# A change to a kernel

A Trainium2 kernel in Tile. Each change is traced through the code before it is run; then its result is given, and at the end why.

## The inputs

From the reference program:

~~~python
kernel_name = 'mk_gnn_ffn_d1_gnn_r32_d85fd0'
~~~

The reference program's inputs, by name, type and shape:

~~~text
x: float32 [625, 512]
src: int32 [10625]
dst: int32 [10625]
edge_type_8: int32 [10625]
L0_gnn_W_self: float32 [512, 512]
L0_gnn_b_self: float32 [512]
L0_gnn_W_rel: float32 [16, 512, 512]
L0_gnn_b_rel: float32 [16, 512]
L0_ffn_router_w: float32 [16, 512]
L0_ffn_gate_w: float32 [16, 512, 1024]
L0_ffn_up_w: float32 [16, 512, 1024]
L0_ffn_down_w: float32 [16, 1024, 512]
~~~

## The kernel

This version passes the check below. Parts that the changes do not touch are left out, as marked.

~~~python
from contextlib import ExitStack
from itertools import chain
import concourse.bass as bass
import concourse.tile as tile
from concourse import mybir
from concourse.bass import ds, ts
from concourse._compat import with_exitstack
F32 = mybir.dt.float32
BF16 = mybir.dt.bfloat16
F16 = mybir.dt.float16
I32 = mybir.dt.int32
U32 = mybir.dt.uint32
AF = mybir.ActivationFunctionType
ALU = mybir.AluOpType
AX = mybir.AxisListType
ET = mybir.EngineType
P = 128
N = 625
NT = 5
NP = NT * P
E = 10625
EC = 84
EP = EC * P
D = 512
KD = D // P
R = 8
NX = 16
F = 1024
KF = F // P
EPS = 1e-5
NCH = EC + NT - 1
HP = P // 2
SMALL, WIDE = 5, 9
ORDER = [14, 0, 5, 6, 1, 7, 8, 2, 9, 10, 3, 11, 12, 13, 4]
SCOL = WIDE + 1
NBS = SCOL + 1 + SMALL
NOV = (2 * N) // P + SMALL
NB = NBS + NOV
SG = 6
CG = 4
AWAY = 4096.0
@with_exitstack
def kernel_body(
    ctx: ExitStack,
    tc: tile.TileContext,
# ... lines 46 to 58 left out
):
    nc = tc.nc
    PSUM = bass.MemoryType.PSUM
    dram = ctx.enter_context(tc.tile_pool(name="dram", bufs=1, space=bass.MemoryType.DRAM))
    const = ctx.enter_context(tc.tile_pool(name="const", bufs=1))
    act = ctx.enter_context(tc.tile_pool(name="act", bufs=1))
    small = ctx.enter_context(tc.tile_pool(name="small", bufs=2))
    wts = ctx.enter_context(tc.tile_pool(name="wts", bufs=2))
    h_tab = [dram.tile([R * NP, D], F32, name=f"h_tab{d}") for d in range(2)]
    hn_rows = dram.tile([NP, D], F32, name="hn_rows")
    xs = act.tile([P, NT, D], F32, name="xs")
    for j in range(NT):
        nc.sync.dma_start(xs[:, j, :], x[ts(j, P), :])
    src_i = const.tile([P, EC], I32, name="src_i")
    dst_i = const.tile([P, EC], I32, name="dst_i")
    rel_i = const.tile([P, EC], I32, name="rel_i")
# ... lines 75 to 77 left out
    rw = const.tile([P, KD, NX], F32, name="rw")
    nc.scalar.dma_start(rw, router_w.rearrange("(k p) e -> p k e", p=P))
    diff = const.tile([P, P], I32, name="diff")
    nc.gpsimd.iota(diff, pattern=[[1, P]], base=0, channel_multiplier=-1)
    ident = const.tile([P, P], F32, name="ident")
    nc.vector.tensor_scalar(ident, diff, 0.0, None, op0=ALU.is_equal)
    before = const.tile([P, P], BF16, name="before")
    nc.vector.tensor_scalar(before, diff, 0.0, None, op0=ALU.is_gt)
    ones = const.tile([P, P], BF16, name="ones")
    nc.vector.memset(ones, 1.0)
    count_i = const.tile([P, P], I32, name="count_i")
    nc.gpsimd.iota(count_i, pattern=[[1, P]], base=0, channel_multiplier=0)
    count_f = const.tile([P, P], F32, name="count_f")
    nc.vector.tensor_copy(count_f, count_i)
    count_h = const.tile([P, P], F16, name="count_h")
    nc.vector.tensor_copy(count_h, count_i)
    zeros = const.tile([P, D], F32, name="zeros")
    nc.vector.memset(zeros, 0.0)
    def layernorm(o):
        mv = small.tile([P, NT, 2], F32, name="mv")
        for j in range(NT):
            st = small.tile([P, 6], F32, name="st")
            nc.vector.bn_stats(st, xs[:, j, :])
            nc.vector.bn_aggr(mv[:, j, :], st)
        var = small.tile([P, NT], F32, name="var")
        nc.vector.tensor_scalar(var, mv[:, :, 1], EPS, None, op0=ALU.add)
        root = small.tile([P, NT], F32, name="root")
        nc.scalar.activation(root, var, AF.Sqrt)
        r0 = small.tile([P, NT], F32, name="r0")
        nc.vector.reciprocal(r0, root)
        t0 = small.tile([P, NT], F32, name="t0")
# ... lines 109 to 111 left out
        r1 = small.tile([P, NT], F32, name="r1")
        nc.vector.tensor_tensor(r1, r0, t0, ALU.mult)
        for j in range(NT):
            nc.vector.tensor_scalar(
                o[:, j, :], xs[:, j, :], mv[:, j, 0:1], r1[:, j : j + 1],
                op0=ALU.subtract, op1=ALU.mult,
            )
    def load_expert(e):
        wg = wts.tile([P, KD, F], F32, name="wg")
        wu = wts.tile([P, KD, F], F32, name="wu")
        wd = wts.tile([P, KF, D], F32, name="wd")
        for t, w in ((wg, gate_w), (wu, up_w), (wd, down_w)):
            s = w[e] if isinstance(e, int) else w[ds(e, 1)].rearrange("o k f -> (o k) f")
            nc.sync.dma_start(t, s.rearrange("(k p) f -> p k f", p=P))
        return wg, wu, wd
    agg = act.tile([P, NT * D], F32, name="agg")
    with ExitStack() as gnn:
        gw = gnn.enter_context(tc.tile_pool(name="gw", bufs=2))
        gact = gnn.enter_context(tc.tile_pool(name="gact", bufs=1))
        gsort = gnn.enter_context(tc.tile_pool(name="gsort", bufs=2))
        goh = gnn.enter_context(tc.tile_pool(name="goh", bufs=3))
        gin = gnn.enter_context(tc.tile_pool(name="gin", bufs=9))
        pt = gnn.enter_context(tc.tile_pool(name="pt", bufs=2, space=PSUM))
        ph = gnn.enter_context(tc.tile_pool(name="ph", bufs=3, space=PSUM))
        pm = gnn.enter_context(tc.tile_pool(name="pm", bufs=2, space=PSUM))
        pslot = gnn.enter_context(tc.tile_pool(name="pslot", bufs=1, space=PSUM))
        def load_w(w, b):
            wt = gw.tile([P, KD, D], F32, name="wt")
            nc.sync.dma_start(wt, w.rearrange("(k p) o -> p k o", p=P))
            bt = gw.tile([P, D], F32, name="bt")
            nc.sync.dma_start(bt, b[None, :].to_broadcast([P, D]))
            return wt, bt
        ws, bs = load_w(w_self, b_self)
        xn = agg.rearrange("p (j d) -> p j d", j=NT)
        layernorm(xn)
        xT = gact.tile([P, KD, NP], F32, name="xT")
        for j in range(NT):
            pT = pt.tile([P, KD, P], F32, name="pT")
            for k in range(KD):
                nc.tensor.transpose(pT[:, k, :], xn[:, j, ts(k, P)], ident)
            nc.scalar.copy(xT[:, :, ts(j, P)], pT)
        def linear(wt, j):
            o = ph.tile([P, D], F32, name="o")
            for k in range(KD):
                nc.tensor.matmul(o, xT[:, k, ts(j, P)], wt[:, k, :], start=(k == 0), stop=(k == KD - 1))
            return o
        for j in range(NT):
            nc.vector.tensor_tensor(agg[:, ts(j, D)], linear(ws, j), bs, ALU.add)
        def relation(d, r):
            wt, bt = load_w(w_rel[d * R + r], b_rel[d * R + r])
            for j in range(NT):
                hs = goh.tile([P, D], F32, name="hs", bufs=3)
                nc.vector.tensor_tensor(hs, linear(wt, j), bt, ALU.add)
                nc.scalar.dma_start(h_tab[d][r * NP + j * P : r * NP + (j + 1) * P, :], hs)
        def sort(d, found):
            key, other = (src_i, dst_i) if d == 0 else (dst_i, src_i)
            row = gsort.tile([P, EC], I32, name="row")
            nc.vector.scalar_tensor_tensor(row, rel_i, float(NP), other, op0=ALU.mult, op1=ALU.add)
            def bits(i, what, by, name, dtype=F32):
                t = gsort.tile([P, EC], I32, name="bits")
                nc.vector.tensor_scalar(t, i, by, None, op0=what)
                o = gsort.tile([P, EC], dtype, name=name)
                nc.vector.tensor_copy(o, t)
                return o
            bucket = bits(key, ALU.logical_shift_right, 7, "bucket")
            local = bits(key, ALU.bitwise_and, P - 1, "local")
            low3 = bits(row, ALU.bitwise_and, 7, "low3")
            vals = gsort.tile([P, EC, 2], F16, name="vals")
            hi = gsort.tile([P, EC], I32, name="bits")
# ... lines 181 to 185 left out
            hot = gsort.tile([P, NT, EC], F32, name="hot", bufs=1)
            upto = gsort.tile([P, NT, EC], F32, name="upto", bufs=1)
# ... lines 188 to 192 left out
            total = gsort.tile([P, NT], BF16, name="total")
            nc.vector.tensor_copy(total, upto[:, :, EC - 1])
            pc = pt.tile([P, 16], F32, name="pc", tag="pT")
            nc.tensor.matmul(pc[:, :NT], ones, total, start=True, stop=True)
            nc.tensor.matmul(pc[:, 8 : 8 + NT], before, total, start=True, stop=True)
            nch_i = gsort.tile([P, NT], I32, name="nch_i")
            nc.vector.tensor_scalar(nch_i, pc[:, :NT], float(P - 1), None, op0=ALU.add)
            nc.vector.tensor_scalar(nch_i, nch_i, 7, None, op0=ALU.logical_shift_right)
            nch = gsort.tile([P, NT], F32, name="nch")
            nc.vector.tensor_copy(nch, nch_i)
            ends = gsort.tile([P, NT], F32, name="ends")
            nc.vector.tensor_tensor_scan(ends, nch, zeros[:, :NT], 0.0, op0=ALU.add, op1=ALU.add)
            off = gsort.tile([P, NT], F32, name="off")
# ... lines 206 to 213 left out
            slot = gsort.tile([P, EC], F32, name="slot")
            nc.vector.tensor_reduce(slot, upto.rearrange("p j c -> p c j"), AX.X, ALU.add)
            slot_i = gsort.tile([P, EC], I32, name="slot_i")
# ... lines 217 to 219 left out
            cols = gsort.tile([P, NCH], F32, name="cols")
# ... lines 221 to 225 left out
            cols_i = gsort.tile([P, NCH], I32, name="cols_i")
            nc.vector.tensor_scalar(cols_i, cols, float(D), None, op0=ALU.mult)
            yield
            ps = pslot.tile([P, 2, NCH], F32, name="ps")
            for g in range(EC // SG):
                cs = ts(g, SG)
                at = gsort.tile([P, SG, P], F16, name="at")
# ... lines 233 to 238 left out
                oc = gsort.tile([P, SG, NCH], F16, name="oc")
# ... lines 240 to 245 left out
                val = gsort.tile([P, SG, 2, NCH], F16, name="val")
# ... lines 247 to 256 left out
            got = gsort.tile([P, 2, NCH], F32, name="got")
            nc.scalar.copy(got, ps)
            low_i = gsort.tile([P, NCH], I32, name="low_i")
            nc.vector.tensor_copy(low_i, got[:, 1, :])
            part = gsort.tile([P, NCH], I32, name="part")
            nc.vector.tensor_scalar(part, low_i, 7, None, op0=ALU.logical_shift_right)
            rows = gsort.tile([P, NCH], I32, name="rows")
# ... lines 264 to 266 left out
            node = gsort.tile([P, NCH], F32, name="node")
# ... lines 268 to 270 left out
        def collect(d, rows, node, cols_i):
            for c in range(NCH):
                g = gin.tile([P, D], F32, name="g")
                nc.gpsimd.indirect_dma_start(
                    out=g, out_offset=None, in_=h_tab[d],
                    in_offset=bass.IndirectOffsetOnAxis(ap=rows[:, c : c + 1], axis=0),
                )
                if c % CG == 0:
                    to = goh.tile([P, CG, P], F32, name="to")
                    nc.vector.tensor_tensor(
                        to,
                        count_f[:, None, :].to_broadcast([P, CG, P]),
                        node[:, c : c + CG, None].to_broadcast([P, CG, P]),
                        ALU.is_equal,
                    )
                m = pm.tile([P, D], F32, name="m")
                nc.tensor.matmul(m, to[:, c % CG, :], g, start=True, stop=True)
                col = nc.values_load(
                    cols_i[0:1, c : c + 1], engines=[ET.DVE], min_val=0, max_val=(NT - 1) * D,
                    skip_runtime_bounds_check_because="a sum of four comparisons, times 512",
                )
                dest = agg[:, ds(col, D)]
                nc.vector.tensor_tensor(dest, dest, m, ALU.add)
        found = ([], [])
        pieces = chain(sort(0, found[0]), sort(1, found[1]))
        next(pieces)
        for r in range(R):
            relation(0, r)
            for _ in range(4):
                next(pieces, None)
        for _ in pieces:
            pass
        collect(0, *found[0])
        for r in range(R):
            relation(1, r)
        collect(1, *found[1])
    with ExitStack() as moe:
        work = moe.enter_context(tc.tile_pool(name="work", bufs=2))
        ract = moe.enter_context(tc.tile_pool(name="ract", bufs=1))
        pg = moe.enter_context(tc.tile_pool(name="pg", bufs=4, space=PSUM))
        pr = moe.enter_context(tc.tile_pool(name="pr", bufs=2, space=PSUM))
        py = moe.enter_context(tc.tile_pool(name="py", bufs=2, space=PSUM))
        for j in range(NT):
            nc.vector.scalar_tensor_tensor(
                xs[:, j, :], agg[:, ts(j, D)], 0.0, xs[:, j, :], op0=ALU.max, op1=ALU.add
            )
        hn = ract.tile([P, NT, D], F32, name="hn")
        layernorm(hn)
        for j in range(NT):
            nc.scalar.dma_start(hn_rows[ts(j, P), :], hn[:, j, :])
            nc.scalar.dma_start(out[ts(j, P), :], xs[:, j, :])
        valid = ract.tile([P, 1], F32, name="valid")
        nc.vector.tensor_scalar(valid, diff[:, 0:1], float(-(N - (NT - 1) * P)), None, op0=ALU.is_gt)
        inval = ract.tile([P, 1], F32, name="inval")
        nc.vector.tensor_scalar(inval, valid, -1.0, None, op0=ALU.add)
        half = ract.tile([P, 1], F32, name="half")
        nc.vector.tensor_scalar(half, diff[:, 0:1], float(-HP), None, op0=ALU.is_le)
        told = ract.tile([P, NT, 2, 5], BF16, name="told")
        token_i = ract.tile([P, NT], I32, name="token_i")
        for j in range(NT):
            nc.vector.tensor_scalar(
                token_i[:, j : j + 1], diff[:, 0:1], -1.0, float(j * P + 1), op0=ALU.mult, op1=ALU.add
            )
        nc.vector.tensor_scalar(
            token_i[:, NT - 1 :], token_i[:, NT - 1 :], valid, None, op0=ALU.mult
        )
        bits = ract.tile([P, NT], I32, name="bits")
# ... lines 338 to 341 left out
        tie = ract.tile([P, NX], F32, name="tie")
        nc.vector.tensor_scalar(tie, count_f[:, :NX], 0.0, 65536.0, op0=ALU.is_equal, op1=ALU.mult)
        nc.vector.tensor_tensor(tie, tie, count_f[:, :NX], ALU.add)
        lg = ract.tile([P, NT, NX], F32, name="lg")
        top = ract.tile([P, NT, 8], F32, name="top")
        idx = ract.tile([P, NT, 8], U32, name="idx")
        for j in range(NT):
            pT = pr.tile([P, KD, P], F32, name="pT")
            for k in range(KD):
                nc.tensor.transpose(pT[:, k, :], hn[:, j, ts(k, P)], ident)
            hT = work.tile([P, KD, P], F32, name="hT", bufs=1)
            nc.scalar.copy(hT, pT)
            pl = py.tile([P, NX], F32, name="pl", tag="y")
            for k in range(KD):
                nc.tensor.matmul(pl, hT[:, k, :], rw[:, k, :], start=(k == 0), stop=(k == KD - 1))
            nc.vector.tensor_copy(lg[:, j, :], pl)
            nc.vector.max(top[:, j, :], lg[:, j, :])
            nc.vector.max_index(idx[:, j, :], top[:, j, :], lg[:, j, :])
        idx_f = ract.tile([P, NT, 2], F32, name="idx_f")
        nc.vector.tensor_copy(idx_f, idx[:, :, :2])
        nc.vector.tensor_scalar(
            idx_f[:, NT - 1], idx_f[:, NT - 1], valid, inval, op0=ALU.mult, op1=ALU.add
        )
        hot2 = ract.tile([P, NT, 2, NX], F32, name="hot2")
        nc.vector.tensor_tensor(
            hot2.rearrange("p j i e -> p (j i) e"),
            count_f[:, None, :NX].to_broadcast([P, 2 * NT, NX]),
            idx_f.rearrange("p j i -> p (j i)")[:, :, None].to_broadcast([P, 2 * NT, NX]),
            ALU.is_equal,
        )
        mask = ract.tile([P, NT, NX], BF16, name="mask")
        nc.vector.tensor_tensor(mask, hot2[:, :, 0], hot2[:, :, 1], ALU.add)
        place = py.tile([P, NT + 1, NX], F32, name="place", tag="y")
        nc.tensor.matmul(place[:, 0, :], before, mask[:, 0, :], start=True, stop=True)
        for j in range(1, NT + 1):
            for i in range(j):
                nc.tensor.matmul(
                    place[:, j, :], ones, mask[:, i, :], start=(i == 0), stop=(j == NT and i == NT - 1)
                )
            if j < NT:
                nc.tensor.matmul(place[:, j, :], before, mask[:, j, :], start=False, stop=True)
        low = ract.tile([P, NT], F32, name="low")
        nc.vector.tensor_tensor(low, top[:, :, 1], top[:, :, 0], ALU.subtract)
        ex = ract.tile([P, NT], F32, name="ex")
        nc.scalar.activation(ex, low, AF.Exp)
        den = ract.tile([P, NT], F32, name="den")
        nc.vector.tensor_scalar(den, ex, 1.0, None, op0=ALU.add)
        wt2 = ract.tile([P, NT, 2], F32, name="wt2")
        nc.vector.reciprocal(wt2[:, :, 0], den)
        nc.vector.tensor_tensor(wt2[:, :, 1], ex, wt2[:, :, 0], ALU.mult)
        nc.vector.tensor_scalar(wt2[:, NT - 1], wt2[:, NT - 1], valid, None, op0=ALU.mult)
        nc.vector.tensor_copy(told[:, :, :, 2], wt2)
        nc.vector.tensor_tensor(wt2, wt2, told[:, :, :, 2], ALU.subtract)
        nc.vector.tensor_copy(told[:, :, :, 3], wt2)
        nc.vector.tensor_tensor(told[:, :, :, 4], wt2, told[:, :, :, 3], ALU.subtract)
        def read(who, nb):
            token = ract.tile([P, nb], F32, name=f"token{nb}")
            nc.vector.scalar_tensor_tensor(
                token, who[:, :, 0], 8.0, who[:, :, 1], op0=ALU.mult, op1=ALU.add
            )
            get = ract.tile([P, nb], I32, name=f"get{nb}")
            nc.vector.tensor_scalar(get, token, -1.0, 0.0, op0=ALU.add, op1=ALU.max)
            weight = ract.tile([P, nb], F32, name=f"weight{nb}")
            nc.vector.tensor_tensor(weight, who[:, :, 2], who[:, :, 3], ALU.add)
            nc.vector.tensor_tensor(weight, weight, who[:, :, 4], ALU.add)
            away = ract.tile([P, nb], F32, name=f"away{nb}")
            nc.vector.tensor_scalar(away, token, 0.0, AWAY, op0=ALU.is_equal, op1=ALU.mult)
            add = ract.tile([P, nb], I32, name=f"add{nb}")
            nc.vector.scalar_tensor_tensor(add, token, -1.0, away, op0=ALU.add, op1=ALU.add)
            return token, get, weight, away, add
        at0 = ract.tile([P, NT, P], BF16, name="at0")
        nc.vector.tensor_tensor(
            at0,
            count_f[:, None, :].to_broadcast([P, NT, P]),
            place[:, :NT, 0:1].to_broadcast([P, NT, P]),
            ALU.is_equal,
        )
        val0 = ract.tile([P, 2 * NT, 5], BF16, name="val0")
        nc.vector.tensor_tensor(
            val0,
            told.rearrange("p j i q -> p (j i) q"),
            hot2.rearrange("p j i e -> p (j i) e")[:, :, 0:1].to_broadcast([P, 2 * NT, 5]),
            ALU.mult,
        )
        pw0 = py.tile([P, 1, 5], F32, name="pw0", tag="y")
        for c in range(2 * NT):
            nc.tensor.matmul(
                pw0[:, 0, :], at0[:, c // 2, :], val0[:, c, :], start=(c == 0), stop=(c == 2 * NT - 1)
            )
        who0 = ract.tile([P, 1, 5], F32, name="who0")
        nc.vector.tensor_copy(who0, pw0)
        _, get0, weight0, _, add0 = read(who0, 1)
        def fetch(get, n=P):
            xb = work.tile([P, D], F32, name="xb", bufs=4)
            nc.gpsimd.indirect_dma_start(
                out=xb[:n], out_offset=None, in_=hn_rows,
                in_offset=bass.IndirectOffsetOnAxis(ap=get[:n], axis=0),
            )
            return xb
        xb0 = fetch(get0)
        def turned(xb, n):
            pT = pr.tile([P, KD, P], F32, name="pT")
            for k in range(KD):
                nc.tensor.transpose(pT[:, k, :n], xb[:n, ts(k, P)], ident[:n, :n])
            xbT = work.tile([P, KD, P], F32, name="xbT")
            nc.vector.tensor_copy(xbT[:, :, :n], pT[:, :, :n])
            return xbT
        def gated(hid, a, u):
            sil = work.tile([P, D], F32, name="sil")
            nc.scalar.activation(sil, a, AF.Silu)
            nc.vector.tensor_tensor(hid, sil, u, ALU.mult)
        def gate_up(wg, wu, xb):
            xbT = turned(xb, P)
            hid = work.tile([P, F], F32, name="hid")
            for f in range(F // D):
                a = pg.tile([P, D], F32, name="a", tag="gu")
                u = pg.tile([P, D], F32, name="u", tag="gu")
                for o, w in ((a, wg), (u, wu)):
                    for k in range(KD):
                        mm = nc.tensor.matmul(
                            o, xbT[:, k, :], w[:, k, ts(f, D)], start=(k == 0), stop=(k == KD - 1)
                        )
                gated(hid[:, ts(f, D)], a, u)
                if f == 0:
                    first_half = mm.ins
            return hid, first_half
        def down(wd, hid, weight, add):
            hidT = work.tile([P, KF, P], F32, name="hidT")
            for f in range(F // D):
                pT = pr.tile([P, KD, P], F32, name="pT")
                for k in range(KD):
                    nc.tensor.transpose(pT[:, k, :], hid[:, ts(f * KD + k, P)], ident)
                nc.scalar.copy(hidT[:, ts(f, KD), :], pT)
            y = py.tile([P, D], F32, name="y")
            for k in range(KF):
                nc.tensor.matmul(y, hidT[:, k, :], wd[:, k, :], start=(k == 0), stop=(k == KF - 1))
            ys = work.tile([P, D], F32, name="ys")
            nc.vector.tensor_scalar(ys, y, weight, None, op0=ALU.mult)
            nc.gpsimd.indirect_dma_start(
                out=out, in_=ys, in_offset=None,
                out_offset=bass.IndirectOffsetOnAxis(ap=add, axis=0),
                bounds_check=NP - 1, oob_is_err=False, compute_op=ALU.add,
            )
        def gate_up64(wg, wu, xb):
            xbT = turned(xb, HP)
            hid = work.tile([P, F], F32, name="hid")
            a = pg.tile([P, D], F32, name="a", tag="gu")
            u = pg.tile([P, D], F32, name="u", tag="gu")
            for o, w in ((a, wg), (u, wu)):
                for k in range(KD):
                    for f in range(F // D):
                        nc.tensor.matmul(
                            o[ts(f, HP), :], xbT[:, k, :HP], w[:, k, ts(f, D)],
                            start=(k == 0), stop=(k == KD - 1),
                        )
            gated(hid[:, :D], a, u)
            return hid, None
        def down64(wd, hid, weight, add):
            hidT = work.tile([P, KF, P], F32, name="hidT")
            pT = pr.tile([P, KD, P], F32, name="pT")
            for k in range(KD):
                nc.tensor.transpose(pT[:, k, :], hid[:, ts(k, P)], ident)
            nc.scalar.copy(hidT[:, :KD, :], pT)
            y = py.tile([P, D], F32, name="y")
            for k in range(KF):
                f, c = k // KD, k % KD
                for h in range(2):
                    nc.tensor.matmul(
                        y[ts(h, HP), : D // 2], hidT[:, c, ts(f, HP)], wd[:, k, ts(h, D // 2)],
                        start=(k == 0), stop=(k == KF - 1),
                    )
            ys = work.tile([P, D], F32, name="ys")
            nc.vector.tensor_scalar(ys[:, : D // 2], y[:, : D // 2], weight, None, op0=ALU.mult)
            nc.gpsimd.indirect_dma_start(
                out=out.rearrange("n (h d) -> (n h) d", h=2), in_=ys[:, : D // 2], in_offset=None,
                out_offset=bass.IndirectOffsetOnAxis(ap=add, axis=0),
                bounds_check=2 * NP - 1, oob_is_err=False, compute_op=ALU.add,
            )
        wg, wu, wd = load_expert(0)
        hid, midst = gate_up(wg, wu, xb0)
        waiting = (down, wd, hid, weight0, add0)
        def row(name):
            return ract.tile([P, NX], F32, name=name)
        key = row("key")
        nc.vector.scalar_tensor_tensor(key, place[:, NT, :], float(NX), tie, op0=ALU.mult, op1=ALU.add)
        less = ract.tile([P, NX, NX], F32, name="less")
        nc.vector.tensor_tensor(
            less,
            key[:, None, :].to_broadcast([P, NX, NX]),
            key[:, :, None].to_broadcast([P, NX, NX]),
            ALU.is_lt,
        )
        rank = row("rank")
        nc.vector.tensor_reduce(rank, less, AX.X, ALU.add)
        turn = ract.tile([1, NX, NX], F32, name="turn")
        nc.vector.tensor_tensor(
            turn,
            rank[0:1, None, :].to_broadcast([1, NX, NX]),
            count_f[0:1, :NX, None].to_broadcast([1, NX, NX]),
            ALU.is_equal,
        )
        nc.vector.tensor_tensor(
            turn, turn, count_f[0:1, None, :NX].to_broadcast([1, NX, NX]), ALU.mult
        )
        whose_f = ract.tile([1, NX], F32, name="whose_f")
        nc.vector.tensor_reduce(whose_f, turn, AX.X, ALU.add)
        whose = ract.tile([1, NX], I32, name="whose")
        nc.vector.tensor_copy(whose, whose_f)
        few, cap, t = row("few"), row("cap"), row("t")
        nc.vector.tensor_scalar(few, rank, float(SMALL), None, op0=ALU.is_lt)
        nc.vector.tensor_scalar(cap, few, float(-HP), float(P), op0=ALU.mult, op1=ALU.add)
        nc.vector.tensor_scalar(t, rank, float(SMALL + WIDE), float(HP), op0=ALU.is_equal, op1=ALU.mult)
        nc.vector.tensor_tensor(cap, cap, t, ALU.add)
        start = row("start")
        nc.vector.tensor_scalar(start, rank, float(P), float(-SMALL * P), op0=ALU.mult, op1=ALU.add)
        nc.vector.scalar_tensor_tensor(
            start, few, float((SCOL + 1 + SMALL) * P), start, op0=ALU.mult, op1=ALU.add
# ... lines 559 to 563 left out
        over_i = ract.tile([P, NX], I32, name="over_i")
# ... lines 565 to 574 left out
        n_more = ract.tile([1, 1], I32, name="n_more")
        nc.vector.tensor_copy(n_more, ends[0:1, NX - 1 : NX])
        later = ract.tile([1, NOV, NX], F32, name="later")
# ... lines 578 to 583 left out
        owner = ract.tile([1, NOV], F32, name="owner")
        nc.vector.tensor_reduce(owner, later, AX.X, ALU.add)
        owner_i = ract.tile([1, NOV], I32, name="owner_i")
        nc.vector.tensor_scalar(owner_i, owner, float(NX - 1), None, op0=ALU.min)
        def each(v):
            return v[:, None, :].to_broadcast([P, NT, NX])
        slot = ract.tile([P, NT, NX], F32, name="slot")
# ... lines 591 to 594 left out
        pick = ract.tile([P, NT, 2, NX], F32, name="pick")
        for i in range(2):
            nc.vector.tensor_tensor(pick[:, :, i], hot2[:, :, i], slot, ALU.mult)
        slot_f = ract.tile([P, 2 * NT], F32, name="slot_f")
        nc.vector.tensor_reduce(slot_f, pick.rearrange("p j i e -> p (j i) e"), AX.X, ALU.add)
        slot_i = ract.tile([P, 2 * NT], I32, name="slot_i")
        nc.vector.tensor_copy(slot_i, slot_f)
        part = ract.tile([P, 2 * NT], I32, name="part")
        sides = []
        for q, (what, by) in enumerate(((ALU.bitwise_and, P - 1), (ALU.logical_shift_right, 7))):
            nc.vector.tensor_scalar(part, slot_i, by, None, op0=what)
            sides.append(ract.tile([P, 2 * NT], F32, name=f"side{q}"))
            nc.vector.tensor_copy(sides[-1], part)
        at = ract.tile([P, 2 * NT, P], BF16, name="at")
# ... lines 609 to 614 left out
        block = ract.tile([P, 2 * NT, NB], BF16, name="block")
        nc.vector.tensor_tensor(
            block,
            count_f[:, None, :NB].to_broadcast([P, 2 * NT, NB]),
            sides[1][:, :, None].to_broadcast([P, 2 * NT, NB]),
            ALU.is_equal,
        )
        val = ract.tile([P, 2 * NT, NB, 5], BF16, name="val")
        nc.vector.tensor_tensor(
            val,
            block[:, :, :, None].to_broadcast([P, 2 * NT, NB, 5]),
            told.rearrange("p j i q -> p (j i) q")[:, :, None, :].to_broadcast([P, 2 * NT, NB, 5]),
            ALU.mult,
        )
        pw = py.tile([P, NB, 5], F32, name="pw", tag="y")
        with tc.issue_after(midst):
            for c in range(2 * NT):
                nc.tensor.matmul(pw, at[:, c, :], val[:, c], start=(c == 0), stop=(c == 2 * NT - 1))
        who = ract.tile([P, NB, 5], F32, name="who")
        nc.vector.tensor_copy(who, pw)
        nc.vector.tensor_copy(who[HP:, SCOL:NBS, :], who[:HP, SCOL:NBS, :])
        token, get_i, weight, away, add_i = read(who, NB)
        add2 = ract.tile([P, NBS - SCOL], F32, name="add2")
        nc.vector.tensor_tensor(add2, token[:, SCOL:NBS], away[:, SCOL:NBS], ALU.add)
        nc.vector.tensor_scalar(add2, add2, 2.0, -2.0, op0=ALU.mult, op1=ALU.add)
        add2_i = ract.tile([P, NBS - SCOL], I32, name="add2_i")
        nc.vector.tensor_scalar(add2_i, add2, half, None, op0=ALU.add)
        turns = []
        for r in ORDER:
            turns.append((r, r - SMALL if r >= SMALL else SCOL + 1 + r))
            if r == SMALL + WIDE:
                turns.append((r, SCOL))
        def rows_of(b):
            return fetch(get_i[:, b : b + 1], P if b < SCOL else HP)
        rows = [rows_of(b) for _, b in turns[:2]]
        held = None
        for i, (r, b) in enumerate(turns):
            if r != held:
                e = nc.values_load(
                    whose[0:1, r : r + 1], engines=[ET.SP], min_val=0, max_val=NX - 1,
                    skip_runtime_bounds_check_because="the place of a one among sixteen",
                )
                wg, wu, wd = load_expert(e)
                held = r
            if i + 2 < len(turns):
                rows.append(rows_of(turns[i + 2][1]))
            wide = b < SCOL
            hid, _ = (gate_up if wide else gate_up64)(wg, wu, rows[i])
            waiting[0](*waiting[1:])
            if wide:
                waiting = (down, wd, hid, weight[:, b : b + 1], add_i[:, b : b + 1])
            else:
                waiting = (down64, wd, hid, weight[:, b : b + 1], add2_i[:, b - SCOL : b - SCOL + 1])
        waiting[0](*waiting[1:])
        n_val = nc.values_load(
            n_more, min_val=0, max_val=NOV,
            skip_runtime_bounds_check_because="the blocks past each expert's slots, of 2 * 625 pairs",
        )
        with tc.For_i(0, n_val, 1) as b:
# ... lines 674 to 676 left out
            )
            wg, wu, wd = load_expert(e_val)
            get = work.tile([P, 1], I32, name="get")
            nc.vector.tensor_copy(get, get_i[:, ds(b + NBS, 1)])
            add = work.tile([P, 1], I32, name="add")
            nc.vector.tensor_copy(add, add_i[:, ds(b + NBS, 1)])
            wgt = work.tile([P, 1], F32, name="wgt")
            nc.vector.tensor_copy(wgt, weight[:, ds(b + NBS, 1)])
            down(wd, gate_up(wg, wu, fetch(get))[0], wgt, add)
def kernel(x, src, dst, edge_type_8, L0_gnn_W_self, L0_gnn_b_self, L0_gnn_W_rel, L0_gnn_b_rel,
           L0_ffn_router_w, L0_ffn_gate_w, L0_ffn_up_w, L0_ffn_down_w):
    import numpy as np
    import concourse.bacc as bacc
    from concourse.bass_utils import run_bass_kernel_spmd
    def edges(a, fill):
        a = np.asarray(a)
        return np.concatenate([a, np.full(EP - E, fill, a.dtype)]).reshape(P, EC)
    x = np.asarray(x)
    arrays = {
        "x": np.concatenate([x, np.zeros((NP - N, D), x.dtype)]),
        "src": edges(src, NP - 1),
        "dst": edges(dst, NP - 1),
        "rel": edges(edge_type_8, 0),
        "w_self": np.asarray(L0_gnn_W_self).T,
        "b_self": np.asarray(L0_gnn_b_self),
        "w_rel": np.asarray(L0_gnn_W_rel).transpose(0, 2, 1),
        "b_rel": np.asarray(L0_gnn_b_rel),
        "router_w": np.asarray(L0_ffn_router_w).T,
        "gate_w": np.asarray(L0_ffn_gate_w),
        "up_w": np.asarray(L0_ffn_up_w),
        "down_w": np.asarray(L0_ffn_down_w),
    }
    arrays = {f"in_{k}": np.ascontiguousarray(v) for k, v in arrays.items()}
    nc = bacc.Bacc("TRN2", target_bir_lowering=False, num_devices=1)
    args = [
        nc.dram_tensor(k, v.shape, mybir.dt.from_np(v.dtype), kind="ExternalInput").ap()
        for k, v in arrays.items()
    ]
    args.append(nc.dram_tensor("out_0", (NP, D), F32, kind="ExternalOutput").ap())
    with tile.TileContext(nc) as tc:
        kernel_body(tc, *args)
    r = run_bass_kernel_spmd(nc, [arrays], core_ids=[0])
    return np.asarray(r.results[0]["out_0"])[:N]
~~~

## The check

Each version is built for the chip and then run in the instruction-level simulator with its race detector on. The run must end, and the outputs must be finite and agree with the reference within bounds. A version can fail by a data race, a semaphore race, a deadlock, NaN or inf, wrong values, a read of memory that it has not written, or a refusal by the build. The simulator fills memory that was never written with NaN and refuses most reads of bytes that still belong to an earlier tile. Tile gives a tile its slot at its first write; tiles of one tag take their slots in the order in which the code first writes them, while other ready work may be reordered; a deadlock over slots is found when the kernel is built.

## Change 1, to the kernel above

~~~diff
--- before.py
+++ after.py
@@ -1,5 +1,5 @@
-from contextlib import ExitStack
-from itertools import chain
+from contextlib import ExitStack, nullcontext
+from itertools import chain, islice
 import concourse.bass as bass
 import concourse.tile as tile
 from concourse import mybir
@@ -116,13 +116,16 @@
                 o[:, j, :], xs[:, j, :], mv[:, j, 0:1], r1[:, j : j + 1],
                 op0=ALU.subtract, op1=ALU.mult,
             )
+    early = []
     def load_expert(e):
         wg = wts.tile([P, KD, F], F32, name="wg")
         wu = wts.tile([P, KD, F], F32, name="wu")
         wd = wts.tile([P, KF, D], F32, name="wd")
         for t, w in ((wg, gate_w), (wu, up_w), (wd, down_w)):
             s = w[e] if isinstance(e, int) else w[ds(e, 1)].rearrange("o k f -> (o k) f")
-            nc.sync.dma_start(t, s.rearrange("(k p) f -> p k f", p=P))
+            behind = tc.issue_after(early.pop(0)) if early else nullcontext()
+            with behind:
+                nc.sync.dma_start(t, s.rearrange("(k p) f -> p k f", p=P))
         return wg, wu, wd
     agg = act.tile([P, NT * D], F32, name="agg")
     with ExitStack() as gnn:
@@ -135,9 +138,11 @@
         ph = gnn.enter_context(tc.tile_pool(name="ph", bufs=3, space=PSUM))
         pm = gnn.enter_context(tc.tile_pool(name="pm", bufs=2, space=PSUM))
         pslot = gnn.enter_context(tc.tile_pool(name="pslot", bufs=1, space=PSUM))
+        loads = []
         def load_w(w, b):
             wt = gw.tile([P, KD, D], F32, name="wt")
-            nc.sync.dma_start(wt, w.rearrange("(k p) o -> p k o", p=P))
+            load = nc.sync.dma_start(wt, w.rearrange("(k p) o -> p k o", p=P))
+            loads.append(load.ins)
             bt = gw.tile([P, D], F32, name="bt")
             nc.sync.dma_start(bt, b[None, :].to_broadcast([P, D]))
             return wt, bt
@@ -163,6 +168,7 @@
                 hs = goh.tile([P, D], F32, name="hs", bufs=3)
                 nc.vector.tensor_tensor(hs, linear(wt, j), bt, ALU.add)
                 nc.scalar.dma_start(h_tab[d][r * NP + j * P : r * NP + (j + 1) * P, :], hs)
+                yield
         def sort(d, found):
             key, other = (src_i, dst_i) if d == 0 else (dst_i, src_i)
             row = gsort.tile([P, EC], I32, name="row")
@@ -291,19 +297,23 @@
                 )
                 dest = agg[:, ds(col, D)]
                 nc.vector.tensor_tensor(dest, dest, m, ALU.add)
+                yield
         found = ([], [])
         pieces = chain(sort(0, found[0]), sort(1, found[1]))
         next(pieces)
         for r in range(R):
-            relation(0, r)
-            for _ in range(4):
+            for _ in relation(0, r):
                 next(pieces, None)
         for _ in pieces:
             pass
-        collect(0, *found[0])
-        for r in range(R):
-            relation(1, r)
-        collect(1, *found[1])
+        early.extend(loads[2:5])
+        chunks = collect(0, *found[0])
+        tiles = chain.from_iterable(relation(1, r) for r in range(R))
+        for i, _ in enumerate(tiles):
+            for _ in islice(chunks, (i + 1) * NCH // (R * NT) - i * NCH // (R * NT)):
+                pass
+        for _ in collect(1, *found[1]):
+            pass
     with ExitStack() as moe:
         work = moe.enter_context(tc.tile_pool(name="work", bufs=2))
         ract = moe.enter_context(tc.tile_pool(name="ract", bufs=1))
@@ -321,8 +331,9 @@
             nc.scalar.dma_start(out[ts(j, P), :], xs[:, j, :])
         valid = ract.tile([P, 1], F32, name="valid")
         nc.vector.tensor_scalar(valid, diff[:, 0:1], float(-(N - (NT - 1) * P)), None, op0=ALU.is_gt)
-        inval = ract.tile([P, 1], F32, name="inval")
-        nc.vector.tensor_scalar(inval, valid, -1.0, None, op0=ALU.add)
+        count_v = ract.tile([P, NX], F32, name="count_v")
+        nc.vector.tensor_scalar(count_v, count_f[:, :NX], 1.0, valid, op0=ALU.add, op1=ALU.mult)
+        nc.vector.tensor_scalar(count_v, count_v, -1.0, None, op0=ALU.add)
         half = ract.tile([P, 1], F32, name="half")
         nc.vector.tensor_scalar(half, diff[:, 0:1], float(-HP), None, op0=ALU.is_le)
         told = ract.tile([P, NT, 2, 5], BF16, name="told")
@@ -357,20 +368,16 @@
             nc.vector.tensor_copy(lg[:, j, :], pl)
             nc.vector.max(top[:, j, :], lg[:, j, :])
             nc.vector.max_index(idx[:, j, :], top[:, j, :], lg[:, j, :])
-        idx_f = ract.tile([P, NT, 2], F32, name="idx_f")
-        nc.vector.tensor_copy(idx_f, idx[:, :, :2])
-        nc.vector.tensor_scalar(
-            idx_f[:, NT - 1], idx_f[:, NT - 1], valid, inval, op0=ALU.mult, op1=ALU.add
-        )
         hot2 = ract.tile([P, NT, 2, NX], F32, name="hot2")
-        nc.vector.tensor_tensor(
-            hot2.rearrange("p j i e -> p (j i) e"),
-            count_f[:, None, :NX].to_broadcast([P, 2 * NT, NX]),
-            idx_f.rearrange("p j i -> p (j i)")[:, :, None].to_broadcast([P, 2 * NT, NX]),
-            ALU.is_equal,
-        )
         mask = ract.tile([P, NT, NX], BF16, name="mask")
-        nc.vector.tensor_tensor(mask, hot2[:, :, 0], hot2[:, :, 1], ALU.add)
+        for j in range(NT):
+            nc.vector.tensor_tensor(
+                hot2[:, j],
+                (count_f if j < NT - 1 else count_v)[:, None, :NX].to_broadcast([P, 2, NX]),
+                idx[:, j, :2, None].to_broadcast([P, 2, NX]),
+                ALU.is_equal,
+            )
+            nc.vector.tensor_tensor(mask[:, j], hot2[:, j, 0], hot2[:, j, 1], ALU.add)
         place = py.tile([P, NT + 1, NX], F32, name="place", tag="y")
         nc.tensor.matmul(place[:, 0, :], before, mask[:, 0, :], start=True, stop=True)
         for j in range(1, NT + 1):
@@ -380,27 +387,15 @@
                 )
             if j < NT:
                 nc.tensor.matmul(place[:, j, :], before, mask[:, j, :], start=False, stop=True)
-        low = ract.tile([P, NT], F32, name="low")
-        nc.vector.tensor_tensor(low, top[:, :, 1], top[:, :, 0], ALU.subtract)
-        ex = ract.tile([P, NT], F32, name="ex")
-        nc.scalar.activation(ex, low, AF.Exp)
-        den = ract.tile([P, NT], F32, name="den")
-        nc.vector.tensor_scalar(den, ex, 1.0, None, op0=ALU.add)
-        wt2 = ract.tile([P, NT, 2], F32, name="wt2")
-        nc.vector.reciprocal(wt2[:, :, 0], den)
-        nc.vector.tensor_tensor(wt2[:, :, 1], ex, wt2[:, :, 0], ALU.mult)
-        nc.vector.tensor_scalar(wt2[:, NT - 1], wt2[:, NT - 1], valid, None, op0=ALU.mult)
-        nc.vector.tensor_copy(told[:, :, :, 2], wt2)
-        nc.vector.tensor_tensor(wt2, wt2, told[:, :, :, 2], ALU.subtract)
-        nc.vector.tensor_copy(told[:, :, :, 3], wt2)
-        nc.vector.tensor_tensor(told[:, :, :, 4], wt2, told[:, :, :, 3], ALU.subtract)
-        def read(who, nb):
+        def rows_to_get(who, nb):
             token = ract.tile([P, nb], F32, name=f"token{nb}")
             nc.vector.scalar_tensor_tensor(
                 token, who[:, :, 0], 8.0, who[:, :, 1], op0=ALU.mult, op1=ALU.add
             )
             get = ract.tile([P, nb], I32, name=f"get{nb}")
             nc.vector.tensor_scalar(get, token, -1.0, 0.0, op0=ALU.add, op1=ALU.max)
+            return token, get
+        def rows_to_add(token, who, nb):
             weight = ract.tile([P, nb], F32, name=f"weight{nb}")
             nc.vector.tensor_tensor(weight, who[:, :, 2], who[:, :, 3], ALU.add)
             nc.vector.tensor_tensor(weight, weight, who[:, :, 4], ALU.add)
@@ -408,7 +403,7 @@
             nc.vector.tensor_scalar(away, token, 0.0, AWAY, op0=ALU.is_equal, op1=ALU.mult)
             add = ract.tile([P, nb], I32, name=f"add{nb}")
             nc.vector.scalar_tensor_tensor(add, token, -1.0, away, op0=ALU.add, op1=ALU.add)
-            return token, get, weight, away, add
+            return weight, away, add
         at0 = ract.tile([P, NT, P], BF16, name="at0")
         nc.vector.tensor_tensor(
             at0,
@@ -416,21 +411,15 @@
             place[:, :NT, 0:1].to_broadcast([P, NT, P]),
             ALU.is_equal,
         )
-        val0 = ract.tile([P, 2 * NT, 5], BF16, name="val0")
-        nc.vector.tensor_tensor(
-            val0,
-            told.rearrange("p j i q -> p (j i) q"),
-            hot2.rearrange("p j i e -> p (j i) e")[:, :, 0:1].to_broadcast([P, 2 * NT, 5]),
-            ALU.mult,
-        )
-        pw0 = py.tile([P, 1, 5], F32, name="pw0", tag="y")
-        for c in range(2 * NT):
-            nc.tensor.matmul(
-                pw0[:, 0, :], at0[:, c // 2, :], val0[:, c, :], start=(c == 0), stop=(c == 2 * NT - 1)
-            )
-        who0 = ract.tile([P, 1, 5], F32, name="who0")
-        nc.vector.tensor_copy(who0, pw0)
-        _, get0, weight0, _, add0 = read(who0, 1)
+        tok0 = ract.tile([P, NT], F16, name="tok0")
+        nc.vector.tensor_tensor(tok0, token_i, mask[:, :, 0], ALU.mult)
+        pw0 = py.tile([P, 1], F32, name="pw0", tag="y")
+        for j in range(NT):
+            nc.tensor.matmul(pw0, at0[:, j, :], tok0[:, j : j + 1], start=(j == 0), stop=(j == NT - 1))
+        get0 = ract.tile([P, 1], I32, name="get0")
+        nc.vector.tensor_scalar(get0, pw0, -1.0, 0.0, op0=ALU.add, op1=ALU.max)
+        token0 = ract.tile([P, 1], F32, name="token0")
+        nc.vector.tensor_copy(token0, pw0)
         def fetch(get, n=P):
             xb = work.tile([P, D], F32, name="xb", bufs=4)
             nc.gpsimd.indirect_dma_start(
@@ -439,32 +428,33 @@
             )
             return xb
         xb0 = fetch(get0)
-        def turned(xb, n):
+        def turned(xb, n, copy=nc.vector.tensor_copy):
             pT = pr.tile([P, KD, P], F32, name="pT")
             for k in range(KD):
                 nc.tensor.transpose(pT[:, k, :n], xb[:n, ts(k, P)], ident[:n, :n])
             xbT = work.tile([P, KD, P], F32, name="xbT")
-            nc.vector.tensor_copy(xbT[:, :, :n], pT[:, :, :n])
+            copy(xbT[:, :, :n], pT[:, :, :n])
             return xbT
         def gated(hid, a, u):
             sil = work.tile([P, D], F32, name="sil")
             nc.scalar.activation(sil, a, AF.Silu)
             nc.vector.tensor_tensor(hid, sil, u, ALU.mult)
+        def gate_up_half(wg, wu, xbT, hid, f):
+            a = pg.tile([P, D], F32, name="a", tag="gu")
+            u = pg.tile([P, D], F32, name="u", tag="gu")
+            for o, w in ((a, wg), (u, wu)):
+                for k in range(KD):
+                    last = nc.tensor.matmul(
+                        o, xbT[:, k, :], w[:, k, ts(f, D)], start=(k == 0), stop=(k == KD - 1)
+                    )
+            gated(hid[:, ts(f, D)], a, u)
+            return last.ins
         def gate_up(wg, wu, xb):
             xbT = turned(xb, P)
             hid = work.tile([P, F], F32, name="hid")
             for f in range(F // D):
-                a = pg.tile([P, D], F32, name="a", tag="gu")
-                u = pg.tile([P, D], F32, name="u", tag="gu")
-                for o, w in ((a, wg), (u, wu)):
-                    for k in range(KD):
-                        mm = nc.tensor.matmul(
-                            o, xbT[:, k, :], w[:, k, ts(f, D)], start=(k == 0), stop=(k == KD - 1)
-                        )
-                gated(hid[:, ts(f, D)], a, u)
-                if f == 0:
-                    first_half = mm.ins
-            return hid, first_half
+                gate_up_half(wg, wu, xbT, hid, f)
+            return hid
         def down(wd, hid, weight, add):
             hidT = work.tile([P, KF, P], F32, name="hidT")
             for f in range(F // D):
@@ -495,7 +485,7 @@
                             start=(k == 0), stop=(k == KD - 1),
                         )
             gated(hid[:, :D], a, u)
-            return hid, None
+            return hid
         def down64(wd, hid, weight, add):
             hidT = work.tile([P, KF, P], F32, name="hidT")
             pT = pr.tile([P, KD, P], F32, name="pT")
@@ -518,8 +508,23 @@
                 bounds_check=2 * NP - 1, oob_is_err=False, compute_op=ALU.add,
             )
         wg, wu, wd = load_expert(0)
-        hid, midst = gate_up(wg, wu, xb0)
-        waiting = (down, wd, hid, weight0, add0)
+        xbT0 = turned(xb0, P, nc.scalar.copy)
+        hid0 = work.tile([P, F], F32, name="hid")
+        midst = gate_up_half(wg, wu, xbT0, hid0, 0)
+        low = ract.tile([P, NT], F32, name="low")
+        nc.vector.tensor_tensor(low, top[:, :, 1], top[:, :, 0], ALU.subtract)
+        ex = ract.tile([P, NT], F32, name="ex")
+        nc.scalar.activation(ex, low, AF.Exp)
+        den = ract.tile([P, NT], F32, name="den")
+        nc.vector.tensor_scalar(den, ex, 1.0, None, op0=ALU.add)
+        wt2 = ract.tile([P, NT, 2], F32, name="wt2")
+        nc.vector.reciprocal(wt2[:, :, 0], den)
+        nc.vector.tensor_tensor(wt2[:, :, 1], ex, wt2[:, :, 0], ALU.mult)
+        nc.vector.tensor_scalar(wt2[:, NT - 1], wt2[:, NT - 1], valid, None, op0=ALU.mult)
+        nc.vector.tensor_copy(told[:, :, :, 2], wt2)
+        nc.vector.tensor_tensor(wt2, wt2, told[:, :, :, 2], ALU.subtract)
+        nc.vector.tensor_copy(told[:, :, :, 3], wt2)
+        nc.vector.tensor_tensor(told[:, :, :, 4], wt2, told[:, :, :, 3], ALU.subtract)
         def row(name):
             return ract.tile([P, NX], F32, name=name)
         key = row("key")
@@ -533,20 +538,6 @@
         )
         rank = row("rank")
         nc.vector.tensor_reduce(rank, less, AX.X, ALU.add)
-        turn = ract.tile([1, NX, NX], F32, name="turn")
-        nc.vector.tensor_tensor(
-            turn,
-            rank[0:1, None, :].to_broadcast([1, NX, NX]),
-            count_f[0:1, :NX, None].to_broadcast([1, NX, NX]),
-            ALU.is_equal,
-        )
-        nc.vector.tensor_tensor(
-            turn, turn, count_f[0:1, None, :NX].to_broadcast([1, NX, NX]), ALU.mult
-        )
-        whose_f = ract.tile([1, NX], F32, name="whose_f")
-        nc.vector.tensor_reduce(whose_f, turn, AX.X, ALU.add)
-        whose = ract.tile([1, NX], I32, name="whose")
-        nc.vector.tensor_copy(whose, whose_f)
         few, cap, t = row("few"), row("cap"), row("t")
         nc.vector.tensor_scalar(few, rank, float(SMALL), None, op0=ALU.is_lt)
         nc.vector.tensor_scalar(cap, few, float(-HP), float(P), op0=ALU.mult, op1=ALU.add)
@@ -626,14 +617,47 @@
             told.rearrange("p j i q -> p (j i) q")[:, :, None, :].to_broadcast([P, 2 * NT, NB, 5]),
             ALU.mult,
         )
+        turn = ract.tile([1, NX, NX], F32, name="turn")
+        nc.vector.tensor_tensor(
+            turn,
+            rank[0:1, None, :].to_broadcast([1, NX, NX]),
+            count_f[0:1, :NX, None].to_broadcast([1, NX, NX]),
+            ALU.is_equal,
+        )
+        nc.vector.tensor_tensor(
+            turn, turn, count_f[0:1, None, :NX].to_broadcast([1, NX, NX]), ALU.mult
+        )
+        whose_f = ract.tile([1, NX], F32, name="whose_f")
+        nc.vector.tensor_reduce(whose_f, turn, AX.X, ALU.add)
+        whose = ract.tile([1, NX], I32, name="whose")
+        tc.keep_in_program_order(nc.vector.tensor_copy(whose, whose_f))
         pw = py.tile([P, NB, 5], F32, name="pw", tag="y")
         with tc.issue_after(midst):
             for c in range(2 * NT):
-                nc.tensor.matmul(pw, at[:, c, :], val[:, c], start=(c == 0), stop=(c == 2 * NT - 1))
+                mm = nc.tensor.matmul(
+                    pw, at[:, c, :], val[:, c], start=(c == 0), stop=(c == 2 * NT - 1)
+                )
+        with tc.issue_after(mm.ins):
+            gate_up_half(wg, wu, xbT0, hid0, 1)
         who = ract.tile([P, NB, 5], F32, name="who")
         nc.vector.tensor_copy(who, pw)
         nc.vector.tensor_copy(who[HP:, SCOL:NBS, :], who[:HP, SCOL:NBS, :])
-        token, get_i, weight, away, add_i = read(who, NB)
+        token, get_i = rows_to_get(who, NB)
+        weight, away, add_i = rows_to_add(token, who, NB)
+        val0 = ract.tile([P, 2 * NT, 3], BF16, name="val0")
+        nc.vector.tensor_tensor(
+            val0, told.rearrange("p j i q -> p (j i) q")[:, :, 2:],
+            hot2.rearrange("p j i e -> p (j i) e")[:, :, 0:1].to_broadcast([P, 2 * NT, 3]), ALU.mult,
+        )
+        pv0 = py.tile([P, 1, 3], F32, name="pv0", tag="y")
+        for c in range(2 * NT):
+            nc.tensor.matmul(
+                pv0[:, 0, :], at0[:, c // 2, :], val0[:, c, :], start=(c == 0), stop=(c == 2 * NT - 1)
+            )
+        who0 = ract.tile([P, 1, 5], F32, name="who0")
+        nc.vector.tensor_copy(who0[:, :, 2:], pv0)
+        weight0, _, add0 = rows_to_add(token0, who0, 1)
+        waiting = (down, wd, hid0, weight0, add0)
         add2 = ract.tile([P, NBS - SCOL], F32, name="add2")
         nc.vector.tensor_tensor(add2, token[:, SCOL:NBS], away[:, SCOL:NBS], ALU.add)
         nc.vector.tensor_scalar(add2, add2, 2.0, -2.0, op0=ALU.mult, op1=ALU.add)
@@ -659,7 +683,7 @@
             if i + 2 < len(turns):
                 rows.append(rows_of(turns[i + 2][1]))
             wide = b < SCOL
-            hid, _ = (gate_up if wide else gate_up64)(wg, wu, rows[i])
+            hid = (gate_up if wide else gate_up64)(wg, wu, rows[i])
             waiting[0](*waiting[1:])
             if wide:
                 waiting = (down, wd, hid, weight[:, b : b + 1], add_i[:, b : b + 1])
@@ -682,7 +706,7 @@
             nc.vector.tensor_copy(add, add_i[:, ds(b + NBS, 1)])
             wgt = work.tile([P, 1], F32, name="wgt")
             nc.vector.tensor_copy(wgt, weight[:, ds(b + NBS, 1)])
-            down(wd, gate_up(wg, wu, fetch(get))[0], wgt, add)
+            down(wd, gate_up(wg, wu, fetch(get)), wgt, add)
 def kernel(x, src, dst, edge_type_8, L0_gnn_W_self, L0_gnn_b_self, L0_gnn_W_rel, L0_gnn_b_rel,
            L0_ffn_router_w, L0_ffn_gate_w, L0_ffn_up_w, L0_ffn_down_w):
     import numpy as np
~~~

### Trace

1. Hunks in order.
- Imports: `nullcontext`, `islice`.
- `load_expert`: first three SP DMAs queued behind `early` entries; tags wg, wu, wd in `wts`.
- `load_w` records `load.ins`.
- `relation` and `collect` become generators; `collect(0)` is interleaved with `relation(1, r)`; touches agg, h_tab, tags wt, bt, hs, g, to, o, m.
- `inval` replaced by `count_v`.
- `hot2`, `mask` built per j from `idx` (U32).
- Softmax block moved later; `read` split in two.
- `tok0` F16, `pw0` [P,1], `get0`, `token0`.
- `turned` takes `copy`; `gate_up_half`; returns drop the tuple.
- Expert 0 split in halves around `pw`; `whose` moved, with `keep_in_program_order`.
- `val0`, `pv0` (tag y), `who0[:, :, 2:]`.

2. Does the new interleave starve `sort`? NCH = 88, R*NT = 40. `relation(0, r)` now yields 5 times, so 40 `next(pieces, None)` instead of 32. `for _ in pieces: pass` drains the rest, so `found` is full before either `collect`. The yield inside the `g` loop of `sort` is left out.

3. Are all chunks traced? i=0: 88//40 − 0 = 2. i=1: 4 − 2 = 2. i=4: 11 − 8 = 3. i=39: 88 − 85 = 3. The sum telescopes to 88, and `yield` follows the add into `dest`, so chunk 87 is complete. `collect(0)` gathers from `h_tab[0]`, all of whose 40 writes are traced earlier; `relation(1)` writes `h_tab[1]`, a separate tile, read only by `collect(1)` after i=39. `rows`, `node`, `cols_i` have 2 slots for two directions.

4. Slot cycle in the interleave? `o` (ph, 3), `m` (pm, 2), `hs` (3), `to` (3), `g` (9) are separate tags, each consumer traced right after its producer. `to` lives 4 chunks, spanning about two relation tiles, and waits on nothing from `relation(1)`. `wt` (2 slots) is released by `linear` matmuls traced before the load two relations on. PSUM: pt 2 + ph 3 + pm 2 + pslot 1 = 8 banks, as before.

5. `early`. `loads` holds w_self at 0 and direction 0's relations at 1..8, so `loads[2:5]` are the `wt` loads of r = 1, 2, 3. `load_expert(0)` pops all three; later calls, the loop's included, get `nullcontext()`. The edges point from later SP DMAs to earlier ones. Could a cycle form? The `wt` loads need only `gw` slots. wg, wu, wd take the first slots of `wts`, a pool opened before `gnn`, whose space coexists with the gnn pools already. The edge orders issue only and no data depends on it.

6. `count_v`. `diff[p, 0] = −p`; `valid` = (−p > −113), so p < 113. (e+1)·valid − 1 gives e on valid rows and −1 on padding rows, and −1 equals no U32 index converted to fp32. Indices are 0..15, exact in the fp32 ALU. The first op mixes an immediate with one pointer scalar, so only one pointer dtype exists. Both `tensor_tensor` inputs are SBUF from partition 0, shape [P, 2, NX]. `idx[:, j, :]` is written by `max_index` for all j beforehand. `is_equal` is an arithmetic compare, not raw-bit mode, so a U32 stream is converted as `diff` is in `ident`. `mask` and `hot2` are fully written over j = 0..4.

7. `tok0`. `token_i` is j·128 + p + 1, at most 625 on valid rows, 0 on padding; F16 holds integers to 2048 exactly. A token's top two experts differ, so `mask[:, :, 0]` is 0 or 1 and the sum equals the old `8·who[0] + who[1]` route. `at0[p, j, s]` is 1 where place = s; tokens not routed to expert 0 contribute 0. `pw0` accumulates j = 0..4 with `start` at j = 0, one group in its bank; `get0` = max(token − 1, 0) reads one PSUM input; `token0` is a DVE copy.

8. Operand types of that matmul. `nc.tensor.matmul(pw0, at0[:, j, :], tok0[:, j : j + 1], ...)` has `at0` BF16 stationary and `tok0` F16 moving. Every other printed matmul pairs equal types: `ones`/`total` BF16, `at`/`val` BF16, `to`/`g` F32, and the sort's `at` and `val` are both declared F16. Is a mixed pair allowed? The Trainium skill does not say. If accepted, 0/1 times an integer ≤ 625 accumulates exactly in fp32. This stays open as a possible refusal. N = 1 fp32 column is within a bank.

9. Tag y in `py`, 2 slots. First writes in order: `pl` ×5, `place`, `pw0`, `pw`, `pv0`, then `y`. `place` holds one slot until its last DVE reader (`key`, `slot`). `pw0` takes the other and frees after `token0`. `pw` can take that. `pv0` needs `place` or `pw` released; both are released by DVE reads traced before it, which do not depend on `pv0`. The first `y` follows `who0`'s copy from `pv0`. No cycle appears.

10. `issue_after(mm.ins)` around the second half. PE order: first half (`midst`), ten `pw` matmuls, then eight second-half matmuls. `pw` needs `val`, which needs `told[..., 2:5]` from Exp on ACT and DVE work; none of it needs the second half. Tag gu has 4 slots: a, u, a, u. `gated`'s ACT and DVE instructions are on other engines and get no edge. `wg`, `wu` still name expert 0 here, since the `turns` loop rebinds them later.

11. Who writes `told` before reads? Components 0, 1 come from left-out lines 338–341, unchanged. Components 2–4 are now written after `midst`, and first read by `val` and then `val0`, both later in the code. `tok0` does not read `told`. ACT runs Silu, Exp, Silu; extra table loads cost time only.

12. `who0` [P,1,5]: only `[:, :, 2:]` is written. `rows_to_add` reads `who[:, :, 2]`, `3`, `4` and takes `token` from `token0`; columns 0, 1 are never read. Names `weight1`, `away1`, `add1` against `weight30` (NB = 16 + 14 = 30) remain distinct tags. `pv0[:, 0, :]` has 3 columns matching `val0[:, c, :]`, c = 0..9.

13. Tag hid, 2 slots: `hid0` is first written at the first half, the first turn's `hid` takes slot two, then `down(hid0)` frees the first. Tag xbT, 2 slots: `xbT0` is released after the second half, before the second turn's. `nc.scalar.copy(xbT, pT)` reads PSUM into SBUF, legal for ACT, and is the sole reader of that bank.

14. `whose` is written before `values_load(whose[0:1, r : r + 1])` in the `turns` loop and reads `rank`, unchanged. `tc.keep_in_program_order` is new; the Trainium skill does not say what it takes. It receives the builder's return value, where `issue_after` receives `.ins`; an argument mismatch would stop the build. As an ordering constraint on one DVE copy whose inputs precede it, it adds no backward edge. The removed `idx_f` and `inval` have no printed reader left; parts of lines 559–614 are left out.

15. Weighing. No race, unwritten read, slot cycle or value change follows from the printed lines. Two points remain possible rather than certain, both at build time: the BF16×F16 matmul of step 8 and the call of step 14. The riskiest new access is the partial `who0`, closed by `nc.vector.tensor_copy(who0[:, :, 2:], pv0)` covering every column read. The forecast is a pass, with a refusal by the build as the main alternative.

Verdict before the run: it passes the check (chance of passing: 66 in 100).

### Result

The version passed the check.

## Why change 1 passed

A near version read memory that it had not written, or went out of bounds:

~~~text
RuntimeError: Attempt to read data for psum tensor pv0_3686 (id: 289) accessed memory that's potentially conflicting with
  - place_3502 (line 381, id: 281)
~~~

From that version to this one:

~~~diff
--- before.py
+++ after.py
@@ -618,4 +618,18 @@
             ALU.mult,
         )
+        turn = ract.tile([1, NX, NX], F32, name="turn")
+        nc.vector.tensor_tensor(
+            turn,
+            rank[0:1, None, :].to_broadcast([1, NX, NX]),
+            count_f[0:1, :NX, None].to_broadcast([1, NX, NX]),
+            ALU.is_equal,
+        )
+        nc.vector.tensor_tensor(
+            turn, turn, count_f[0:1, None, :NX].to_broadcast([1, NX, NX]), ALU.mult
+        )
+        whose_f = ract.tile([1, NX], F32, name="whose_f")
+        nc.vector.tensor_reduce(whose_f, turn, AX.X, ALU.add)
+        whose = ract.tile([1, NX], I32, name="whose")
+        tc.keep_in_program_order(nc.vector.tensor_copy(whose, whose_f))
         pw = py.tile([P, NB, 5], F32, name="pw", tag="y")
         with tc.issue_after(midst):
@@ -636,11 +650,11 @@
             hot2.rearrange("p j i e -> p (j i) e")[:, :, 0:1].to_broadcast([P, 2 * NT, 3]), ALU.mult,
         )
-        pv0 = py.tile([P, 1, 5], F32, name="pv0", tag="y")
+        pv0 = py.tile([P, 1, 3], F32, name="pv0", tag="y")
         for c in range(2 * NT):
             nc.tensor.matmul(
-                pv0[:, 0, 2:], at0[:, c // 2, :], val0[:, c, :], start=(c == 0), stop=(c == 2 * NT - 1)
+                pv0[:, 0, :], at0[:, c // 2, :], val0[:, c, :], start=(c == 0), stop=(c == 2 * NT - 1)
             )
         who0 = ract.tile([P, 1, 5], F32, name="who0")
-        nc.vector.tensor_copy(who0, pv0)
+        nc.vector.tensor_copy(who0[:, :, 2:], pv0)
         weight0, _, add0 = rows_to_add(token0, who0, 1)
         waiting = (down, wd, hid0, weight0, add0)
@@ -650,18 +664,4 @@
         add2_i = ract.tile([P, NBS - SCOL], I32, name="add2_i")
         nc.vector.tensor_scalar(add2_i, add2, half, None, op0=ALU.add)
-        turn = ract.tile([1, NX, NX], F32, name="turn")
-        nc.vector.tensor_tensor(
-            turn,
-            rank[0:1, None, :].to_broadcast([1, NX, NX]),
-            count_f[0:1, :NX, None].to_broadcast([1, NX, NX]),
-            ALU.is_equal,
-        )
-        nc.vector.tensor_tensor(
-            turn, turn, count_f[0:1, None, :NX].to_broadcast([1, NX, NX]), ALU.mult
-        )
-        whose_f = ract.tile([1, NX], F32, name="whose_f")
-        nc.vector.tensor_reduce(whose_f, turn, AX.X, ALU.add)
-        whose = ract.tile([1, NX], I32, name="whose")
-        nc.vector.tensor_copy(whose, whose_f)
         turns = []
         for r in ORDER:
~~~

The easiest place to break was expert 0's weight path, where the change drops the two token columns and keeps three. The matmuls write `pv0[:, 0, :]`, all 3 columns of `pv0 = py.tile([P, 1, 3], ...)`, and `nc.vector.tensor_copy(who0[:, :, 2:], pv0)` reads exactly those. `who0` stays 5 wide, but `rows_to_add` reads only `who[:, :, 2]`, `who[:, :, 3]` and `who[:, :, 4]` and takes the token from `token0`.

The near version declared `pv0` as `[P, 1, 5]`, wrote only `pv0[:, 0, 2:]`, and copied the whole tile with `tensor_copy(who0, pv0)`. Columns 0 and 1 had no writer under that name. The message names both tiles: the read of `pv0_3686` conflicts with `place_3502`, an earlier tile of tag `y`, so `pv0` sat in the slot that `place` had left. The deciding rule comes from the check: most reads of bytes that still belong to an earlier tile are refused. In the kernel before the change, the 5-wide `pw0` was safe because its matmuls wrote all of `pw0[:, 0, :]`.

On a chip the near version's two stale columns would likely land in columns of `who0` that no printed line reads (not run). The pass settles nothing about the chip, the BF16 `at0` with F16 `tok0` matmul included.

The trace in hindsight. One detail is false, without effect on the verdict: step 11 says components 2–4 of `told` are first read by `val`, but the last two `ALU.subtract` lines of the softmax block already read components 2 and 3, each right after the copy that writes it. Step 12 decided it: it matched the 3 columns of `pv0[:, 0, :]` to `val0[:, c, :]` and showed that columns 0 and 1 of `who0` go unread. Step 15 named the closing line, though it placed the risk in `who0`, while the near version broke on the read of `pv0`.

The result settles both open doubts for the build and the simulator: the BF16 by F16 matmul of step 8 and the argument of `keep_in_program_order` in step 14 were accepted. Steps 2, 9, 11 and 14 rested partly on left-out lines: the yield in the `g` loop of `sort`, the last reader of `place`, components 0 and 1 of `told`, and readers of `idx_f` and `inval`.

To carry over. When a change narrows what an accumulation writes into a PSUM tile that shares a tag with earlier tiles, compare the columns the matmuls write with the columns the evacuating copy reads, and then with the columns later readers take from the destination.
